# A change to a kernel

A Trainium2 kernel in Tile for eight cores. Each change is traced through the code before it is run; then its result is given, and at the end why.

## The inputs

From the reference program:

~~~python
kernel_name = 'mk_conv_preact_d2_conv_nchw512_d53f94'
~~~

The reference program's inputs, by name, type and shape, before any split over the cores:

~~~text
x: bfloat16 [2, 512, 64, 64]
L0_conv_ln_w: bfloat16 [512]
L0_conv_ln_b: bfloat16 [512]
L0_conv_in_proj_w: bfloat16 [2048, 512]
L0_conv_conv_w: bfloat16 [1024, 4]
L0_conv_conv_b: bfloat16 [1024]
L0_conv_x_proj_w: bfloat16 [64, 1024]
L0_conv_dt_proj_w: bfloat16 [1024, 32]
L0_conv_dt_proj_b: bfloat16 [1024]
L0_conv_A_log: bfloat16 [1024, 16]
L0_conv_D_skip: bfloat16 [1024]
L0_conv_out_proj_w: bfloat16 [512, 1024]
L1_conv_w_qkv: bfloat16 [1536, 512]
L1_conv_w_out: bfloat16 [512, 512]
L1_conv_b_out: bfloat16 [512]
~~~

## The kernel

This version passes the check below. Parts that the changes do not touch are left out, as marked.

~~~python
import concourse.bass as bass
import concourse.tile as tile
from contextlib import ExitStack
from concourse import mybir
from concourse.libnrt import PhysicalAddress, get_dma_mask_from_physical, logical_to_physical_core_id
from concourse.kernels.custom_comms.mesh import (
    tile_mesh_allgather_device,
    tile_mesh_alltoall_device,
)
BF = mybir.dt.bfloat16
F32 = mybir.dt.float32
H16 = mybir.dt.float16
# ... lines 13 to 20 left out
T = 512
NCH = L // T
N = 16
NP = N // 2
CH = [(0, 2), (2, 2), (4, 2), (6, 2)]
def input_shard_spec():
    return {}
def kernel(tc, ins, outs):
    nc = tc.nc
    PE, V, S, G, SP = nc.tensor, nc.vector, nc.scalar, nc.gpsimd, nc.sync
    with tc.manual_schedule(engines={mybir.EngineType.Activation}):
        body(tc, nc, PE, V, S, G, SP, ins, outs)
def body(tc, nc, PE, V, S, G, SP, ins, outs):
# ... lines 34 to 37 left out
    d0 = (pid % 4) * 256
    pidv = nc.vector.partition_id()
    b4 = (pidv // 4) * 4
    def P0(n):
        return ins["L0_conv_" + n]
    def P1(n):
        return ins["L1_conv_" + n]
    with ExitStack() as top:
        cst = top.enter_context(tc.sbuf_pool(name="cst", bufs=1))
        misc = top.enter_context(tc.psum_pool(name="misc", bufs=2))
        dram = top.enter_context(tc.tile_pool(name="dram", bufs=2, space=bass.MemoryType.DRAM))
        alt = {"pool": None, "i": 0}
        def mps(shape, dt=F32):
            if alt["pool"] is not None:
                alt["i"] += 1
                if alt["i"] % 2:
                    return alt["pool"].tile(shape, dt, tag=alt["tag"], name="m")
            return misc.tile(shape, dt, tag="m", name="m")
        def ctile(shape, dt, name):
            return cst.tile(shape, dt, name=name)
        def rsqrt_eps(dst, src, tmp, eps):
            V.tensor_scalar(tmp, src, 0.0, eps, ALU.max, ALU.add)
            G.tensor_tensor(dst, tmp, mhalf[:, 0:dst.shape[-1]], ALU.pow)
        def lnexp():
            S.preload_act_table_set("natural_log_exp_and_others")
        lnexp()
        late = {}
        bo = ctile([128, 4], F32, "bo")
        eps5 = 1e-5
        mhalf = ctile([128, 8], F32, "mhalf")
        ident = ctile([128, 128], BF, "ident")
        identh = ctile([128, 128], H16, "identh")
        gm = ctile([128, 128], F32, "gm")
        lp = top.enter_context(tc.sbuf_pool(name="late", bufs=1, side="right"))
        x2 = lp.tile([128, 4, 2, T], BF, name="x2")
        pro_st = ExitStack()
        pro = pro_st.enter_context(tc.sbuf_pool(name="pro", bufs=1, side="right"))
        with ExitStack() as ph1:
            big = ph1.enter_context(tc.sbuf_pool(name="big", bufs=1))
            ck = ph1.enter_context(tc.sbuf_pool(name="ck", bufs=2))
            wk = ph1.enter_context(tc.sbuf_pool(name="wk", bufs=3))
            scs = ExitStack()
            sc = scs.enter_context(tc.sbuf_pool(name="sc", bufs=1))
            psb = scs.enter_context(tc.psum_pool(name="psb", bufs=2))
            psy = scs.enter_context(tc.psum_pool(name="psy", bufs=1))
            ddr = ph1.enter_context(tc.tile_pool(name="ddr", bufs=1, space=bass.MemoryType.DRAM))
            alt["pool"] = psb
            alt["tag"] = "bp"
            def bt(shape, dt, name):
                return big.tile(shape, dt, name=name)
            xst = [ck.tile([128, 4, T], BF, name="xst", tag="xq", bufs=3) for _ in range(2)]
            xsv = x[bass.ds(bidx, 1), :, bass.ds((pid % 4) * 16, 16), :].rearrange("b (g p) h w -> p (b g) (h w)", p=128)
            for i in range(2):
                for hf in range(2):
                    SP.dma_start(out=xst[i][:, 2 * hf:2 * hf + 2, :], in_=xsv[:, 2 * hf:2 * hf + 2, i * T:(i + 1) * T])
            xv = x[bass.ds(bidx, 1), :, :, :].rearrange("b (g p) h w -> p (b g) (h w)", p=128)
            state = {p: {} for p in range(NCH)}
            st_c = {c: {} for c in range(len(CH))}
            def load(p, pool=None):
                if pool is None:
                    xc = ck.tile([128, 4, T], BF, name="xc", tag="xc")
                else:
                    xc = sc.tile([128, 4, T], BF, name="xcp", tag="cbc", bufs=8)
# ... lines 101 to 108 stand in the diff
            V.memset(wsel[:, bass.ds(b4, 4)], 1.0)
            V.memset(mhalf[:], -0.5)
            V.memset(ident[:], 1.0)
            G.affine_select(out=ident[:], in_=ident[:], pattern=[[-1, 128]], compare_op=ALU.is_equal,
                            fill=0.0, base=0, channel_multiplier=1)
            V.memset(gm[:], 1.0 / 16.0)
            G.affine_select(out=gm[:], in_=gm[:], pattern=[[-16, 8], [0, 16]], compare_op=ALU.is_ge,
                            fill=0.0, base=0, channel_multiplier=1)
            G.affine_select(out=gm[:], in_=gm[:], pattern=[[16, 8], [0, 16]], compare_op=ALU.is_ge,
                            fill=0.0, base=15, channel_multiplier=-1)
            o512 = pro.tile([128, 128], F32, name="o512")
            V.memset(o512[:], 1.0 / 512.0)
            onesh = bt([128, 128], H16, "onesh")
            V.memset(onesh[:], 1.0)
            hlast = bt([128, 2, N], BF, "hlast")
            V.memset(hlast[:], 0.0)
            wdt = pro.tile([128, 2, 128], BF, name="wdt")
# ... lines 126 to 135 stand in the diff
            junk = psb.tile([128, T], F32, name="junk", tag="bp")
            s3h = bt([128, 2, 2], F32, "s3h")
            for i in range(2):
                for cb in range(3):
                    V.bn_stats(bst1[:, cb, i, :], xst[i][:, cb, :])
                S.activation(junk[:], xst[i][:, 3, :], AF.Copy, accum_out=s3h[:, 0, i:i + 1])
                S.activation(junk[:], xst[i][:, 3, :], AF.Square, accum_out=s3h[:, 1, i:i + 1])
            for cb in range(3):
                V.bn_aggr(mv1[:, cb, :], bst1[:, cb, :, :])
            sq1 = bt([128, 3], F32, "sq1")
            V.tensor_mul(sq1[:], mv1[:, :, 0], mv1[:, :, 0])
            V.tensor_copy(stq[:, 0, 0:3], mv1[:, :, 0])
            V.tensor_add(stq[:, 1, 0:3], mv1[:, :, 1], sq1[:])
            s3 = bt([128, 2], F32, "s3")
            V.tensor_add(s3[:], s3h[:, :, 0], s3h[:, :, 1])
            V.tensor_scalar(stq[:, :, 3], s3[:], 1.0 / 1024, None, ALU.mult)
            sta1 = pro.tile([128, 8, 8], F32, name="sta1")
# ... lines 153 to 181 stand in the diff
            dgd = [ddr.tile([128 * 2049], H16, name=f"dgd{j}") for j in range(NP)]
            def zero(j):
                SP.dma_start(out=dgd[j][0:128 * 2048].rearrange("(p f) -> p f", f=2048), in_=zt[:].rearrange("p a b c -> p (a b c)"))
            for j in range(2, NP):
# ... lines 186 to 194 stand in the diff
                    PE.transpose(ps[0:s_.shape[1], i * 128:i * 128 + s_.shape[0]], s_, ident[0:s_.shape[0], 0:s_.shape[0]])
                for dst, sl in dst_list:
                    if eng == "v":
                        V.tensor_copy(dst, ps[sl])
                    else:
                        S.activation(dst, ps[sl], AF.Copy)
            warmer = {"ps": psy.tile([128, 2 * T], F32, name="y"), "mm": (ident, xst[0])}
            def warm(n):
                ps = warmer["ps"] if "ps" in warmer else misc.tile([128, T], F32, tag="m", name="m")
                lhs, rhs = warmer["mm"]
                for _ in range(n):
                    PE.matmul(ps[:, 0:T], lhs[:], rhs[:, 0, :], start=True, stop=True)
            wT = pro.tile([128, 4, 512], BF, name="wT")
            wxpT = bt([128, 2, 64], H16, "wxpT")
            wdtT = bt([128, 2, 128], H16, "wdtT")
            A = alog
            cdg = bt([128, 2, 4, 128], H16, "cdg")
            ddg = bt([128, 2, 128], H16, "ddg")
# ... lines 213 to 234 stand in the diff
                else:
                    xq = sc.tile([128, 4, T], BF, name="xqp", tag="cbc", bufs=8)
                xc = state[p]["xc"]
                if eng == "v":
                    V.tensor_mul(xq[:], xc[:], xc[:])
                elif eng == "g":
                    G.tensor_tensor(xq[:], xc[:], xc[:], ALU.mult)
                else:
# ... lines 243 to 249 stand in the diff
            V.tensor_reduce(out=st4[:], in_=st8[:].rearrange("p r f -> p f r"), axis=AX.X, op=ALU.add)
            gps = mps([128, 8])
            PE.matmul(gps[:], gm[:], st4[:], start=True, stop=True)
            warm(5)
            mE = bt([128, 8], F32, "mE")
            V.tensor_scalar(mE[:], gps[:], 0.25, None, ALU.mult)
            m2 = bt([128, 4], F32, "m2")
            V.tensor_mul(m2[:], mE[:, 0:4], mE[:, 0:4])
            var = bt([128, 4], F32, "var")
            V.tensor_sub(var[:], mE[:, 4:8], m2[:])
# ... lines 260 to 265 stand in the diff
            PE.matmul(ops[:], o512[:], oo[:], start=True, stop=True)
            scc = bt([128, 4, 3], BF, "scc")
            V.tensor_scalar(scc[:, :, 0], sg, 1.0 / 512, None, ALU.mult)
            V.scalar_tensor_tensor(scc[:, :, 1], sg, 2.0 / 512, oo[:, 0:4], ALU.mult, ALU.mult)
            V.scalar_tensor_tensor(scc[:, :, 2], sg, 1.0 / 512, sg, ALU.mult, ALU.mult)
            O12 = bt([128, 3], F32, "O12")
            V.tensor_reduce(out=O12[:], in_=ops[:].rearrange("p (a b) -> p a b", a=3), axis=AX.X, op=ALU.add)
            isb = bt([128, 1], F32, "isb")
            V.reciprocal(isb[:], O12[:, 2:3])
# ... lines 275 to 302 stand in the diff
                for tb in range(4):
                    for cb in range(4):
                        PE.matmul(ps[:, tb, 0:2], xc[:, cb, tb * 128:(tb + 1) * 128], scc[:, cb, 0:2], start=cb == 0, stop=cb == 3)
                    for cb in range(4):
                        PE.matmul(ps[:, tb, 2:3], xq[:, cb, tb * 128:(tb + 1) * 128], scc[:, cb, 2:3], start=cb == 0, stop=cb == 3)
                state[p]["lps"] = ps
            def ln_d(p):
                ps = state[p]["lps"]
                ts = wk.tile([128, 4, 4], F32, name="ts", bufs=4)
                mu, e2, nv = ts[:, 0, :], ts[:, 1, :], ts[:, 2, :]
                V.tensor_reduce(out=e2, in_=ps[:, :, 1:3], axis=AX.X, op=ALU.add)
                V.tensor_scalar(mu, ps[:, :, 0], O12[:, 0:1], None, ALU.add)
                V.scalar_tensor_tensor(nv, mu, -1.0, mu, ALU.mult, ALU.mult)
                V.scalar_tensor_tensor(nv, e2, O12[:, 1:2], nv, ALU.add, ALU.add)
                V.tensor_scalar(nv, nv, 0.0, eps5, ALU.max, ALU.add)
# ... lines 318 to 332 stand in the diff
                rp = mps([128, T])
                PE.matmul(rp[:], onesh[:], dgr[:].rearrange("p a b -> p (a b)"), start=True, stop=True)
                rwp = mps([2, T])
                for tb in range(4):
                    PE.matmul(rwp[:, tb * 128:(tb + 1) * 128], rr2[:, tb, :], identh[:], start=True, stop=True)
                def e():
                    rb = ck.tile([128, T], H16, name="rb", bufs=2)
                    S.activation(rb[:], rp[:], AF.Copy)
                    rw = rwt[p % 2]
                    S.activation(rw[0:2, :], rwp[:], AF.Copy)
                    state[p].update(rb=rb, rw=rw)
                return e
            def mkxr(p, parts=1):
                xr = ck.tile([128, 4, T], H16, name="xr", tag="xq", bufs=3)
                w_ = 4 // parts
                for i in range(0, 4, w_):
                    V.tensor_tensor(xr[:, i:i + w_, :], state[p]["xc"][:, i:i + w_, :],
                                    state[p]["rb"][:].unsqueeze(1).to_broadcast([128, w_, T]), ALU.mult)
                state[p].update(xr=xr)
            def inproj(p, o):
                s_ = state[p]
                q = mps([128, T])
                for cb in range(4):
                    PE.matmul(q[:], wTs[:, cb, o * 128:(o + 1) * 128], s_["xr"][:, cb, :], start=cb == 0, stop=False)
                PE.matmul(q[:], c12[:, o * 128:(o + 1) * 128], s_["rw"][:], start=False, stop=True)
                return q
            def cstart(c):
                s_ = st_c[c]
                s_["xs"] = ck.tile([128, 2, 2 * T], H16, name="xs", tag="xs")
                s_["zs"] = ck.tile([128, 2, 2 * T], H16, name="zs", tag="zs")
            ev = {}
            def mkxin(p):
                xi = ck.tile([128, 2, T + 3], H16, name="xin")
                if p == 0:
                    V.memset(xi[:, :, 0:3], 0.0)
                else:
                    S.activation(xi[:, :, 0:3], state[p - 1]["xin"][:, :, T:T + 3], AF.Copy)
# ... lines 370 to 379 stand in the diff
                for j in range(4):
                    PE.matmul(q[:], cdg[:, k, j, :], xi[:, k, j:j + T], start=j == 0, stop=j == 3)
                return lambda: S.activation(st_c[c]["xs"][:, k, i * T:(i + 1) * T], q[:], fn, bias=cb_[:, k:k + 1])
            def silu_x(c):
                W = CH[c][1] * T
                for k in range(2):
                    t_ = st_c[c]["xs"]
                    S.activation(t_[:, k, 0:W], t_[:, k, 0:W], AF.Silu)
            def silu_z(c):
                W = CH[c][1] * T
                for k in range(2):
                    t_ = st_c[c]["zs"]
                    S.activation(t_[:, k, 0:W], t_[:, k, 0:W], AF.Silu)
            def xproj(c, i):
                s_ = st_c[c]
                if i == 0:
                    s_["xd"] = ck.tile([64, 2 * T], H16, name="xd", tag="sm", bufs=2)
                xs = s_["xs"]
                q = mps([64, T])
                for k in range(2):
                    PE.matmul(q[:], wxpT[:, k, :], xs[:, k, i * T:(i + 1) * T], start=k == 0, stop=k == 1)
                def e():
                    S.activation(s_["xd"][:, i * T:(i + 1) * T], q[:], AF.Copy)
                    if c == 0:
                        xgather(c, i, i + 1)
                    elif i == CH[c][1] - 1:
                        xgather(c, 0, i + 1)
                return e
            def xgather(c, i0, i1):
                s_ = st_c[c]
                cs = slice(i0 * T, i1 * T)
                agd = dram.tile([8, 64, (i1 - i0) * T], H16, name=f"agd{i1 - i0}")
                tile_mesh_allgather_device(tc, agd[:], s_["xd"][:, cs], "R p c -> S R p c", replica_groups=RG, stream="xd")
                if i0 == 0:
                    s_["pd"] = ck.tile([128, 2, 2 * T], H16, name="pd", bufs=1)
                SP.dma_start(out=s_["pd"][:, :, cs],
                             in_=agd[bass.ds(bidx * 4, 4), :, :].rearrange("(j r) p c -> (r p) j c", j=2))
            def bmm(c):
                np_ = CH[c][1]
                s_ = st_c[c]
                pd = s_["pd"]
                q = mps([128, 8, N])
                for tb in range(4 * np_):
# ... lines 423 to 428 stand in the diff
                s_ = st_c[c]
                pd = s_["pd"]
                if i == 0:
                    s_["cc"] = ck.tile([N, 2 * T], BF, name="cc", tag="sm", bufs=2)
                q = mps([N, T])
                for j in range(2):
                    PE.matmul(q[:], selC[:], pd[:, j, i * T:(i + 1) * T], start=j == 0, stop=j == 1)
                def e():
                    if c == 0:
                        V.tensor_copy(s_["cc"][:, i * T:(i + 1) * T], q[:])
                    else:
                        S.activation(s_["cc"][:, i * T:(i + 1) * T], q[:], AF.Copy)
                    if i == np_ - 1:
                        s_["cd"] = dram.tile([N, 2 * T], BF, name="cd")
                        SP.dma_start(out=s_["cd"][:, 0:np_ * T], in_=s_["cc"][:, 0:np_ * T])
                return e
            def dtmm(c, k, i, fn=AF.Identity):
                s_ = st_c[c]
                if i == 0:
                    s_.setdefault("delta", []).append(ck.tile([128, 2 * T], F32, name="delta", tag="delta", bufs=3))
                q = mps([128, T])
                for j in range(2):
                    PE.matmul(q[:], wdtT[:, k, :], s_["pd"][:, j, i * T:(i + 1) * T], start=j == 0, stop=j == 1)
                return lambda: S.activation(s_["delta"][k][:, i * T:(i + 1) * T], q[:], fn, bias=dtb[:, k:k + 1])
            def splus(c):
                W = CH[c][1] * T
                for k in range(2):
                    d_ = st_c[c]["delta"][k]
                    S.activation(d_[:, 0:W], d_[:, 0:W], AF.Softplus)
                lnexp()
            def mkdu(c, k, eng=None, i=None):
                s_ = st_c[c]
                W = CH[c][1] * T
                if i is not None:
                    if i == 0:
                        s_["du"] = [ck.tile([128, 2 * T], H16, name="du", tag="sm", bufs=2)]
                    cs = slice(i * T, (i + 1) * T)
                    V.tensor_tensor(s_["du"][k][:, cs], s_["delta"][k][:, cs], s_["xs"][:, k, cs], ALU.mult)
                    return
                du = ck.tile([128, 2 * T], H16, name="du", tag="sm", bufs=2)
                (eng or V).tensor_tensor(du[:, 0:W], s_["delta"][k][:, 0:W], s_["xs"][:, k, 0:W], ALU.mult)
                s_.setdefault("du", []).append(du)
            def mkduT(c, k, eng="s"):
                s_ = st_c[c]
                np_ = CH[c][1]
                du = s_["du"][k]
                pt = mps([128, 8, 128], H16)
                for tb in range(4 * np_):
                    PE.transpose(pt[:, tb, :], du[:, tb * 128:(tb + 1) * 128], identh[:])
                def e():
                    duT = ck.tile([128, 8, 128], H16, name="duT", bufs=3)
                    if eng == "v":
                        V.tensor_copy(duT[:, 0:4 * np_, :], pt[:, 0:4 * np_, :])
                    else:
                        S.activation(duT[:, 0:4 * np_, :], pt[:, 0:4 * np_, :], AF.Copy)
                    s_.setdefault("duT", []).append(duT)
                return e
            def bcl(c, j, direct=False):
                p0, np_ = CH[c]
                s_ = st_c[c]
                W = np_ * T
                tb = 4 * np_
                dg = sc.tile([128, 2, 8, 128], H16, name="dg", bufs=8)
                if direct:
                    for i in range(2):
                        n = 2 * j + i
                        G.affine_select(out=dg[:, i, 0:tb, :], in_=s_["bT"][:, 0:tb, n:n + 1].to_broadcast([128, tb, 128]),
                                        pattern=[[0, tb], [1, 128]], compare_op=ALU.is_equal, fill=0.0, base=0,
                                        channel_multiplier=-1)
                else:
                    dv = dgd[j][:].rearrange("(p f) -> p f", f=2049)[:, 0:2048].rearrange("p (i t f) -> p i t f", i=2, f=128)[:, :, 0:tb, 0]
                    for i in range(2):
                        SP.dma_start(out=dv[:, i, :], in_=s_["bT"][:, 0:tb, 2 * j + i])
# ... lines 502 to 510 left out
            def flush():
                c, k, n, g_ = pend.pop(0)
                np_ = CH[c][1]
# ... lines 514 to 522 left out
            def gate(c, k):
                np_ = CH[c][1]
                s_ = st_c[c]
                W = np_ * T
# ... lines 527 to 532 left out
            def main(c, hooks):
                np_ = CH[c][1]
                s_ = st_c[c]
                W = np_ * T
                for st in range(2 * N):
# ... lines 538 to 542 left out
                    dg = s_["dg"][n // 2]
# ... lines 544 to 559 left out
            def xoload(c):
                p0, np_ = CH[c]
# ... lines 562 to 568 left out
            def post(c, b, oh):
                p0, np_ = CH[c]
                ya, xo = st_c[c]["ya"], st_c[c]["xo"]
                woT = late["woT"]
                W = np_ * 64
# ... lines 574 to 583 left out
            def open_late():
# ... lines 585 to 587 left out
                lq = ph1.enter_context(tc.sbuf_pool(name="lq", bufs=1, side="right", reuse_waits="tile"))
# ... lines 589 to 603 left out
            def w2tr(j, cb):
                if cb == 0:
                    late["w2", j] = ck.tile([128, 4, 512], H16, name="w2T", tag="xq", bufs=3) if j < 3 else \
                        ck.tile([128, 4, 512], H16, name="w2T", tag="pd", bufs=1)
# ... lines 608 to 611 left out
            def early_stats():
                for i in range(8):
                    src = x2[:, i % 4, i // 4, 0:CH[-1][0] * 64]
                    S.activation(jk[:, 0:CH[-1][0] * 64], src, AF.Copy, accum_out=so[:, 0, i:i + 1])
                    S.activation(jk[:, 0:CH[-1][0] * 64], src, AF.Square, accum_out=so[:, 1, i:i + 1])
            def phase2():
                w2 = ph1.enter_context(tc.sbuf_pool(name="w2", bufs=1, reuse_waits="tile"))
# ... lines 619 to 632 left out
                c, np_, W = NC_ - 1, CH[-1][1], CH[-1][1] * 64
# ... lines 634 to 753 left out
                def ipart(b):
# ... lines 755 to 760 left out
                    for r_ in range(8):
                        PE.matmul(p[:].rearrange("p a b -> p (a b)"), ident[:], cxv[:, r_, 0:256], start=r_ == 0, stop=r_ == 7)
                    for h in range(2):
                        ps_ = slice(h * 64, h * 64 + 64)
                        V.tensor_tensor(bd[b][ps_, :, h * 64:h * 64 + 64], p[ps_, :, :],
                                        rs[ps_, :].unsqueeze(2).to_broadcast([64, 4, 64]), ALU.mult)
                def opart(b):
                    oh = w2.tile([128, 4, T], H16, name="oh", tag=f"xn{b}")
                    for o in range(4):
                        p = qps([128, T])
                        PE.matmul(p[:], bd[b][:, o, :], B[b]["qs"][:, o, :], start=True, stop=True)
                        S.activation(oh[:, o, :], p[:], AF.Copy)
                    B[b]["oh"] = oh
                def ypart(b):
                    oh = B[b]["oh"]
                    yf[b] = ck.tile([128, 4, T], BF, name="yf", tag="xs")
                    for o in range(4):
                        p = qps([128, T])
                        for cb in range(4):
                            PE.matmul(p[:], wo2T[:, cb, o * 128:(o + 1) * 128], oh[:, cb, :], start=cb == 0, stop=cb == 3)
                        V.scalar_tensor_tensor(yf[b][:, o, :], p[:], bo[:, o:o + 1], x2[:, o, b, :], ALU.add, ALU.add)
                def send(cc, b):
                    fb = fin[4 * b:4 * b + 4]
                    for arm in tc.SwitchCoreId([mybir.EngineType.Pool, mybir.EngineType.SP, mybir.EngineType.DVE]):
# ... lines 785 to 791 left out
                        else:
# ... lines 793 to 795 left out
                            for o in range(4):
                                cc.wait_inc(cc.sems[4 * b + o], inc, acquire=[fb[o][:]])
                                for hf in range(2):
                                    st = stg[(8 * b + 2 * o + hf) % len(stg)]
                                    cs = slice(hf * 256, hf * 256 + 256)
                                    V.tensor_copy(st[:, :, 0, :], yf[b][:, o, cs].rearrange("p (c f) -> p c f", f=64))
                                    V.tensor_copy(st[:, :, 1:8, :], fb[o][:, 1:8, cs].rearrange("p r (c f) -> p c r f", f=64))
                                    SP.dma_start(out=ov[:, o, b, hf * 2048:hf * 2048 + 2048], in_=st[:].rearrange("p c r f -> p (c r f)"))
# ... lines 804 to 817 left out
                opart(0)
                cpart(1)
                cgather(1)
                with tc.collective(replica_groups=RG, shared_outs=[f_[:] for f_ in fin], sems=8) as cc:
                    ypart(0)
                    ipart(1)
                    send(cc, 0)
                    qpart(1)
                    opart(1)
                    ypart(1)
                    send(cc, 1)
            ov = out[:, :, :, :].rearrange("b (g p) h w -> p g b (h w)", p=128)
# ... lines 830 to 889 stand in the diff
                bcl(0, j)
            pst.close()
            open_late()
            NC_ = len(CH)
            with tc.manual_schedule(engines={mybir.EngineType.PE, mybir.EngineType.DVE}):
                for c in range(NC_):
                    hooks, first = {}, {}
                    def at(s_, f, *a):
                        hooks.setdefault(s_, []).append(lambda: f(*a))
                    def unit(s_, f, *a, lag=1):
                        box = []
# ... lines 901 to 903 left out
                    at(3, mkdu, c, 1, G)
                    unit(6, mkduT, c, 1)
                    if d < NC_:
# ... lines 907 to 909 left out
                        for i in range(nq):
                            q = q0 + i
                            at(i, mkxr, q)
                            at(2 + 2 * i, mkxin, q)
                            for o in range(2):
                                unit(2 + 2 * i + o, xin, q, o)
                                unit(6 + 2 * i + o, conv, d, i, o)
                                unit(11 + 4 * i + o, zin, d, i, o, lag=2 - o)
                        at(12, silu_x, d)
                        at(12, lnexp)
                        for i in range(nq):
                            unit(13 + i, xproj, d, i)
                        unit(19 + w, bmm, d)
                        for i in range(nq):
                            unit(20 + w + i, cmm, d, i)
# ... lines 925 to 933 left out
                        unit(30, mkduT, d, 0)
                    if e < NC_:
                        r0, nr = CH[e]
                        for i in range(nr):
                            r_ = r0 + i
                            at(2 + i, load, r_)
                            at(14 + 4 * i, square, r_, "s")
                            at(17 + 3 * i, ln_a, r_)
                            at(18 + 3 * i, ln_d, r_)
                            at(26 + w, ln_e, r_)
                            unit(29 + i, ln_c, r_)
# ... lines 945 to 953 left out
                    if c == NC_ - 1:
                        warmer["mm"] = None
                        for j in range(4):
                            at(8 * j - 8 if j > 1 else 0, w2load, j)
                            for cb in range(4):
                                unit(3 + 7 * j + cb, w2tr, j, cb)
                        for st_ in range(28, 2 * N):
                            at(st_, lambda: warmer.update(mm=(identh, late["w2", 0])))
# ... lines 962 to 973 left out
~~~

## The check

Each version is built for the chip and then run in the instruction-level simulator with its race detector on. The run must end, and the outputs must be finite and agree with the reference within bounds. A version can fail by a data race, a semaphore race, a deadlock, NaN or inf, wrong values, a read of memory that it has not written, or a refusal by the build. The simulator fills memory that was never written with NaN and refuses most reads of bytes that still belong to an earlier tile. Tile gives a tile its slot at its first write; tiles of one tag take their slots in the order in which the code first writes them, while other ready work may be reordered; a deadlock over slots is found when the kernel is built. The race detector takes semaphore waits and drains, with what follows from them, as order. Queue order serves between TensorE's matmuls and transposes, except in the row-tile case below; on another engine it does not order a compute instruction's write after an earlier compute instruction's read, whatever the distance. It also counts as data races, when nothing orders them, two engines on one PSUM bank and 32-partition quadrant, reads included; two matmuls from different row tiles of one tiling mode into one bank and quadrant; and two Pool instructions in which different Q7 cores both read or both write the same 16 partitions, the cores being counted from each operand's start partition. A wait on an engine's compute instruction covers its earlier compute instructions. Most reads of SBUF or PSUM bytes last written under another tensor's name are refused, padding included.

## Change 1, to the kernel above

~~~diff
--- before.py
+++ after.py
@@ -101,8 +101,18 @@
                 SP.dma_start(out=xc[:], in_=xv[:, :, p * T:(p + 1) * T])
                 state[p]["xc"] = xc
             pst = ExitStack()
-            pst.enter_context(tc.manual_schedule(engines={mybir.EngineType.PE, mybir.EngineType.DVE, mybir.EngineType.SP}))
+            pst.enter_context(tc.manual_schedule(engines={mybir.EngineType.PE, mybir.EngineType.DVE, mybir.EngineType.SP, mybir.EngineType.Pool}))
+            def loadb(src, shape, name):
+                t = bt(shape, BF, name + "_b")
+                SP.dma_start(out=t[:], in_=src)
+                return t, bt(shape, F32, name)
+            alog_b, alog = loadb(P0("A_log")[bass.ds(d0, 256), :].rearrange("(k p) n -> p k n", p=128), [128, 2, N], "alog")
             load(0)
+            lnw_b, lnw = loadb(P0("ln_w")[:].rearrange("(g p) -> p g", p=128), [128, 4], "lnw")
+            lnb_b = bt([128, 4], BF, "lnb_b")
+            SP.dma_start(out=lnb_b[:], in_=P0("ln_b")[:].rearrange("(g p) -> p g", p=128))
+            cw_b, cw = loadb(P0("conv_w")[bass.ds(d0, 256), :].rearrange("(k p) n -> p k n", p=128), [128, 2, 4], "cw")
+            cb_b, cb_ = loadb(P0("conv_b")[bass.ds(d0, 256)].rearrange("(k p) -> p k", p=128), [128, 2], "cbias")
             load(1)
             wsel = pro.tile([128, 8], F32, name="wsel")
             V.memset(wsel[:], 0.0)
@@ -126,10 +136,12 @@
             V.memset(wdt[:], 0.0)
             rwt = [bt([128, T], H16, f"rw{i}") for i in range(2)]
             c12 = bt([128, 512], H16, "c12")
+            zt = sc.tile([128, 2, 8, 128], H16, name="zt", tag="dg", bufs=8)
+            G.memset(zt[:], 0.0)
             for t_ in rwt + [c12]:
-                V.memset(t_[:], 0.0)
-            zt = sc.tile([128, 2, 8, 128], H16, name="zt", tag="dg", bufs=8)
-            V.memset(zt[:], 0.0)
+                G.memset(t_[:], 0.0)
+            for t_ in rwt:
+                G.memset(t_[0:3, :], 1.0)
             stq = bt([128, 2, 4], F32, "stq")
             bst1 = pro.tile([128, 3, 2, 6], F32, name="bst1")
             mv1 = pro.tile([128, 3, 2], F32, name="mv1")
@@ -153,29 +165,19 @@
             tile_mesh_allgather_device(tc, sta1[:], stq[:].rearrange("p a b -> p (a b)"), "R p f -> S p R f", replica_groups=RG)
             hold = ddr.tile([128 * 8], F32, name="hold")
             SP.dma_start(out=hold[:].rearrange("(p f) -> p f", p=128), in_=stq[:].rearrange("p a b -> p (a b)"))
-            def loadb(src, shape, name):
-                t = bt(shape, BF, name + "_b")
-                SP.dma_start(out=t[:], in_=src)
-                return t, bt(shape, F32, name)
             wsrc = ck.tile([128, 4, 512], BF, name="wsrc", tag="xq", bufs=3)
             SP.dma_start(out=wsrc[:, 0:2, :],
                          in_=P0("in_proj_w")[bass.ds(d0, 256), :].rearrange("(k p) c -> p k c", p=128))
             SP.dma_start(out=wsrc[:, 2:4, :],
                          in_=P0("in_proj_w")[bass.ds(d0 + 1024, 256), :].rearrange("(k p) c -> p k c", p=128))
-            lnw_b, lnw = loadb(P0("ln_w")[:].rearrange("(g p) -> p g", p=128), [128, 4], "lnw")
-            lnb_b = bt([128, 4], BF, "lnb_b")
-            SP.dma_start(out=lnb_b[:], in_=P0("ln_b")[:].rearrange("(g p) -> p g", p=128))
             wxp = pro.tile([64, 256], BF, name="wxp")
             SP.dma_start(out=wxp[:], in_=P0("x_proj_w")[:, bass.ds(d0, 256)])
             for q in range(2):
                 SP.dma_start(out=wdt[:, :, q * 64:q * 64 + 32],
                              in_=P0("dt_proj_w")[bass.ds(d0, 256), :].rearrange("(k p) r -> p k r", p=128))
-            cw_b, cw = loadb(P0("conv_w")[bass.ds(d0, 256), :].rearrange("(k p) n -> p k n", p=128), [128, 2, 4], "cw")
-            cb_b, cb_ = loadb(P0("conv_b")[bass.ds(d0, 256)].rearrange("(k p) -> p k", p=128), [128, 2], "cbias")
             load(2, sc)
             load(3, sc)
             dtb_b, dtb = loadb(P0("dt_proj_b")[bass.ds(d0, 256)].rearrange("(k p) -> p k", p=128), [128, 2], "dtb")
-            alog_b, alog = loadb(P0("A_log")[bass.ds(d0, 256), :].rearrange("(k p) n -> p k n", p=128), [128, 2, N], "alog")
             dsk_b, dsk = loadb(P0("D_skip")[bass.ds(d0, 256)].rearrange("(k p) -> p k", p=128), [128, 2], "dsk")
             bob = bt([128, 4], BF, "bob")
             SP.dma_start(out=bob[:], in_=P1("b_out")[:].rearrange("(g p) -> p g", p=128))
@@ -186,9 +188,7 @@
                 zero(j)
             V.tensor_copy(identh[:], ident[:])
             selB = bt([128, N], H16, "selB")
-            V.tensor_add(selB[:], ident[:, 32:48], ident[:, 96:112])
             selC = bt([128, N], H16, "selC")
-            V.tensor_add(selC[:], ident[:, 48:64], ident[:, 112:128])
             def transpose_to(dst_list, src_list, eng):
                 ps = mps([128, 128 * len(src_list)], BF)
                 for i, s_ in enumerate(src_list):
@@ -213,22 +213,23 @@
             def wtrans(cb):
                 transpose_to([(wT[:, cb, :], (slice(None), slice(0, 512)))],
                              [wsrc[:, o, cb * 128:(cb + 1) * 128] for o in range(4)], "s")
-            def small_weights():
+            def conv_weights():
                 V.tensor_copy(cw[:], cw_b[:])
                 V.tensor_copy(cb_[:], cb_b[:])
                 for k in range(2):
+                    for j in range(4):
+                        S.activation(cdg[:, k, j, :], ident[:], AF.Copy, scale=cw[:, k, j:j + 1])
+            def proj_weights():
+                for k in range(2):
                     transpose_to([(wxpT[:, k, :], (slice(None), slice(0, 64)))], [wxp[:, k * 128:(k + 1) * 128]], "v")
                 for k in range(2):
-                    for j in range(4):
-                        V.tensor_scalar(cdg[:, k, j, :], ident[:], cw[:, k, j:j + 1], None, ALU.mult)
-                for k in range(2):
                     transpose_to([(wdtT[:, k, :], (slice(None), slice(0, 128)))], [wdt[:, k, :]], "v")
+            def small_weights():
                 V.tensor_copy(dtb[:], dtb_b[:])
-                V.tensor_copy(alog[:], alog_b[:])
                 V.tensor_copy(dsk[:], dsk_b[:])
                 V.tensor_copy(bo[:], bob[:])
                 for k in range(2):
-                    V.tensor_scalar(ddg[:, k, :], ident[:], dsk[:, k:k + 1], None, ALU.mult)
+                    S.activation(ddg[:, k, :], ident[:], AF.Copy, scale=dsk[:, k:k + 1])
             def square(p, eng, pool=None):
                 if pool is None:
                     xq = ck.tile([128, 4, T], BF, name="xq", tag="xq", bufs=3)
@@ -243,7 +244,13 @@
                     S.activation(xq[:], xc[:], AF.Square)
                 state[p]["xq"] = xq
             warm(10)
+            warmer["mm"] = (ident, state[0]["xc"])
             square(0, "v")
+            V.tensor_copy(alog[:], alog_b[:])
+            S.activation(A[:], alog[:], AF.Exp)
+            S.preload_act_table_set("silu_and_others")
+            V.tensor_copy(lnw[:], lnw_b[:])
+            conv_weights()
             st8 = pro.tile([128, 8, 8], F32, name="st8")
             V.tensor_tensor(st8[:], sta1[:], wsel[:].unsqueeze(2).to_broadcast([128, 8, 8]), ALU.mult)
             st4 = bt([128, 8], F32, "st4")
@@ -260,6 +267,8 @@
             oo = bt([128, 12], F32, "oo")
             sg = oo[:, 8:12]
             rsqrt_eps(sg, var[:], var[:], eps5)
+            square(1, "v")
+            V.tensor_scalar(A[:], A[:], -1.0, None, ALU.mult)
             V.scalar_tensor_tensor(oo[:, 0:4], mE[:, 0:4], -1.0, sg, ALU.mult, ALU.mult)
             V.tensor_mul(oo[:, 4:8], oo[:, 0:4], oo[:, 0:4])
             ops = mps([128, 12])
@@ -275,28 +284,20 @@
             isb2 = bt([128, 1], F32, "isb2")
             V.tensor_mul(isb2[:], isb[:], isb[:])
             lws = bt([128, 4], F32, "lws")
-            l2 = bt([128, 4, 2], BF, "l2")
+            l2 = bt([128, 4, 3], BF, "l2")
             wTs = big.tile([128, 4, 512], H16, name="wTs", tag="wTs")
-            c3 = bt([128, 4], F32, "c3")
-            def wscale():
-                V.tensor_copy(lnw[:], lnw_b[:])
-                V.scalar_tensor_tensor(lws[:], lnw[:], isb[:], sg, ALU.mult, ALU.mult)
-                for cb in range(4):
-                    wtrans(cb)
-                    V.tensor_scalar(wTs[:, cb, :], wT[:, cb, :], lws[:, cb:cb + 1], None, ALU.mult)
+            def wprep():
                 V.tensor_scalar(l2[:, :, 0], lnw[:], -1.0, None, ALU.mult)
                 V.tensor_mul(l2[:, :, 1], lnw[:], oo[:, 0:4])
+                V.tensor_scalar(l2[:, :, 2], lnb_b[:], O12[:, 2:3], None, ALU.mult)
+            def wscale():
+                for cb in range(4):
+                    V.tensor_scalar(wTs[:, cb, :], wT[:, cb, :], lws[:, cb:cb + 1], None, ALU.mult)
             def wconst():
-                c12p = mps([2, 512])
+                c12p = mps([3, 512])
                 for cb in range(4):
                     PE.matmul(c12p[:], l2[:, cb, :], wT[:, cb, :], start=cb == 0, stop=cb == 3)
-                S.activation(c12[0:2, :], c12p[:], AF.Copy, scale=isb[0:2, :])
-                c3p = mps([128, 4])
-                for o in range(4):
-                    for cb in range(4):
-                        PE.matmul(c3p[:, o:o + 1], wT[:, cb, o * 128:(o + 1) * 128], lnb_b[:, cb:cb + 1],
-                                  start=cb == 0, stop=cb == 3)
-                S.activation(c3[:], c3p[:], AF.Copy)
+                S.activation(c12[0:3, :], c12p[:], AF.Copy, scale=isb[0:3, :])
             def ln_a(p):
                 xc, xq = state[p]["xc"], state[p]["xq"]
                 ps = mps([128, 4, 3])
@@ -318,15 +319,16 @@
                 V.tensor_scalar(nv, nv, isb2[:], None, ALU.mult)
                 G.tensor_tensor(ts[:, 3, :], nv, mhalf[:, 0:4], ALU.pow)
                 state[p]["ts"] = ts
-            def ln_e(p):
+            def ln_e(p, E=None):
+                E = E or V
                 ts = state[p]["ts"]
                 mu, r = ts[:, 0, :], ts[:, 3, :]
                 rr2 = wk.tile([128, 4, 2], H16, name="rr2", bufs=4)
-                V.tensor_mul(rr2[:, :, 0], mu, r)
-                V.tensor_copy(rr2[:, :, 1], r)
                 dgr = wk.tile([128, 4, 128], H16, name="dgr", bufs=2)
                 for tb in range(4):
-                    V.tensor_scalar(dgr[:, tb, :], identh[:], r[:, tb:tb + 1], None, ALU.mult)
+                    E.tensor_scalar(dgr[:, tb, :], identh[:], r[:, tb:tb + 1], None, ALU.mult)
+                E.tensor_tensor(rr2[:, :, 0], mu, r, ALU.mult)
+                E.tensor_copy(rr2[:, :, 1], r)
                 state[p].update(rr2=rr2, dgr=dgr)
             def ln_c(p):
                 rr2, dgr = state[p]["rr2"], state[p]["dgr"]
@@ -370,10 +372,10 @@
                 state[p]["xin"] = xi
             def xin(p, o):
                 q = inproj(p, o)
-                return lambda: S.activation(state[p]["xin"][:, o, 3:3 + T], q[:], AF.Identity, bias=c3[:, o:o + 1])
-            def zin(c, i, k, fn=AF.Identity):
+                return lambda: S.activation(state[p]["xin"][:, o, 3:3 + T], q[:], AF.Copy)
+            def zin(c, i, k, fn=AF.Copy):
                 q = inproj(CH[c][0] + i, 2 + k)
-                return lambda: S.activation(st_c[c]["zs"][:, k, i * T:(i + 1) * T], q[:], fn, bias=c3[:, 2 + k:3 + k])
+                return lambda: S.activation(st_c[c]["zs"][:, k, i * T:(i + 1) * T], q[:], fn)
             def conv(c, i, k, fn=AF.Identity):
                 xi = state[CH[c][0] + i]["xin"]
                 q = mps([128, T])
@@ -423,6 +425,8 @@
                     for j in range(2):
                         PE.matmul(q[:, tb, :], pd[:, j, tb * 128:(tb + 1) * 128], selB[:], start=j == 0, stop=j == 1)
                 s_["bT"] = ck.tile([128, 8, N], H16, name="bT", bufs=1)
+                if c == 0:
+                    return lambda: V.tensor_copy(s_["bT"][:, 0:4 * np_, :], q[:, 0:4 * np_, :])
                 return lambda: S.activation(s_["bT"][:, 0:4 * np_, :], q[:, 0:4 * np_, :], AF.Copy)
             def cmm(c, i):
                 np_ = CH[c][1]
@@ -830,60 +834,78 @@
             def now(f):
                 f()
             ln_a(0)
+            ln_a(1)
             ln_d(0)
+            for cb in range(4):
+                wtrans(cb)
+            ln_d(1)
+            V.scalar_tensor_tensor(lws[:], lnw[:], isb[:], sg, ALU.mult, ALU.mult)
             ln_e(0)
+            wprep()
+            ln_e(1)
+            warm(2)
+            ec0 = ln_c(0)
             wscale()
-            now(ln_c(0))
-            square(1, "v")
+            now(ec0)
             wconst()
-            ln_a(1)
             mkxr(0, 2)
-            ln_d(1)
-            ln_e(1)
+            now(ln_c(1))
+            mkxr(1, 2)
             mkxin(0)
             cstart(0)
-            xin0 = [xin(0, 0)]
-            now(xin0[0])
-            now(ln_c(1))
-            mkxr(1)
-            now(xin(0, 1))
-            small_weights()
-            S.activation(A[:], alog[:], AF.Exp)
-            S.preload_act_table_set("silu_and_others")
-            V.tensor_scalar(A[:], A[:], -1.0, None, ALU.mult)
+            for o in range(2):
+                now(xin(0, o))
+            proj_weights()
+            V.tensor_add(selB[:], ident[:, 32:48], ident[:, 96:112])
+            V.tensor_add(selC[:], ident[:, 48:64], ident[:, 112:128])
             mkxin(1)
             for o in range(2):
                 now(xin(1, o))
+            small_weights()
             square(2, "v", sc)
             square(3, "v", sc)
-            for i in range(2):
-                for k in range(2):
-                    now(conv(0, i, k, AF.Silu))
-                now(xproj(0, i))
-            for i in range(2):
-                for k in range(2):
-                    now(zin(0, i, k, AF.Silu))
+            now(conv(0, 0, 0, AF.Silu))
+            now(conv(0, 0, 1, AF.Silu))
+            now(conv(0, 1, 0, AF.Silu))
+            now(xproj(0, 0))
+            now(conv(0, 1, 1, AF.Silu))
+            ln_a(2)
+            now(xproj(0, 1))
+            ln_a(3)
+            ln_d(2)
+            ln_d(3)
+            ln_e(2)
+            ln_e(3)
+            for k in range(2):
+                now(zin(0, 0, k, AF.Silu))
+            now(ln_c(2))
+            for k in range(2):
+                now(zin(0, 1, k, AF.Silu))
+            now(ln_c(3))
+            S.preload_act_table_set("softplus")
             for j in range(2):
                 zero(j)
-            for p in (2, 3):
-                ln_a(p)
-                ln_d(p)
-                ln_e(p)
-            for p in (2, 3):
-                now(ln_c(p))
-            S.preload_act_table_set("softplus")
             warm(6)
+            now(cmm(0, 0))
             for k in range(2):
                 now(dtmm(0, k, 0, AF.Softplus))
             mkdu(0, 0, i=0)
+            pt0 = mps([128, 8, 128], H16)
+            duT0 = ck.tile([128, 8, 128], H16, name="duT", bufs=3)
+            st_c[0]["duT"] = [duT0]
+            def half_duT(i):
+                for tb in range(4 * i, 4 * i + 4):
+                    PE.transpose(pt0[:, tb, :], st_c[0]["du"][0][:, tb * 128:(tb + 1) * 128], identh[:])
+                V.tensor_copy(duT0[:, 4 * i:4 * i + 4, :], pt0[:, 4 * i:4 * i + 4, :])
+            half_duT(0)
             now(bmm(0))
             now(dtmm(0, 0, 1, AF.Softplus))
             mkdu(0, 0, i=1)
-            now(cmm(0, 0))
+            ec = cmm(0, 1)
             now(dtmm(0, 1, 1, AF.Softplus))
             lnexp()
-            now(mkduT(0, 0, "v"))
-            now(cmm(0, 1))
+            half_duT(1)
+            now(ec)
             bcl(0, 0, True)
             bcl(0, 1, True)
             for j in range(2, NP):
~~~

### Trace

1. Hunks in order.
   - Hunk 1 puts Pool under manual order and moves `loadb` and the loads of `alog_b`, `lnw_b`, `lnb_b`, `cw_b`, `cb_b` earlier.
   - Hunk 2 moves the `zt`, `rwt` and `c12` memsets to Pool and sets `rwt` rows 0:3 to 1.0.
   - Hunks 3 and 4 drop the old loads and the early `selB`/`selC` adds.
   - Hunk 5 splits `small_weights` and moves `cdg`/`ddg` to ScalarE.
   - Hunks 6 and 7 swap the warm operand to `xc` of load 0 and move the `A` work and `square(1)`.
   - Hunk 8 widens `l2` to 3 columns, adds `wprep`, and drops `c3`.
   - Hunks 9 and 10 reorder `ln_e` and remove the biases.
   - Hunk 11 evacuates `bmm(0)` on V.
   - Hunk 12 reorders the prologue and splits the first du transpose in two.

2. Does the folded bias give the same number? The old code added `c3 = sum wT*lnb` at evacuation. Now `l2[:, :, 2] = lnb_b * O12[:, 2:3]`, and `S.activation(c12[0:3, :], c12p[:], AF.Copy, scale=isb[0:3, :])` multiplies by `isb`. `V.reciprocal(isb[:], O12[:, 2:3])` makes the two cancel. Row 2 of `c12` is therefore the bias row, up to bf16 and fp16 rounding. `c12p` is [3, 512] fp32, which is 2048 bytes, one bank.

3. Is row 2 of the moving operand 1.0 whenever `inproj` reads it? `G.memset(t_[0:3, :], 1.0)` follows the zero memset of the same tile, and both start at partition 0, so the same core writes those rows. `S.activation(rw[0:2, :], rwp[:], AF.Copy)` rewrites rows 0 and 1 only, for every p. Rows 3 to 127 stay zero in both operands. Row 2 keeps 1.0 through the kernel's main part, so that sum holds.

4. Are the `rwt` buffers overwritten too early? Parity p%2 gives p=0 and p=2 the same tile. The new order issues both `zin(0, 0, k)`, then `ln_c(2)`, then both `zin(0, 1, k)`, then `ln_c(3)`. The last readers of `rwt[0]` come before its rewrite, and the same goes for `rwt[1]`. `rb` has two slots, and `mkxr(0)` and `mkxr(1)` have consumed both by then.

5. Tag `xq`, 3 slots: the first writes are xst0, xst1, wsrc, xq0, xq1, xr0, xr1. `square(1, "v")` now comes before `wtrans` frees wsrc, so xq0 and xq1 must take both xst slots. Does anything still read xst0? `warm(10)` does, and `warmer["mm"] = (ident, state[0]["xc"])` stands right after it; `warm(5)` then reads xc0. So xst0 is released before V reaches `square(1)`. xr0 and xr1 come after `ln_a(0)`, `ln_a(1)` and the four `wtrans`, so slots are free.

6. That swap pins xc0 instead, in tag `xc` with two slots. Its last printed prologue read is `warm(6)`. Loads 2 and 3 use tag `cbc`, and the next `xc` write is `load(r_)` in `main`. If `main` kept warming with xc0, load 5 could starve. The body of `main` at 538-542 is left out; the printed lines show no such call there, so no fault can be rested on it.

7. PSUM slots: `mps` alternates between two pools of two slots.
   - `ln_a(0)`, `ln_a(1)` and `wtrans` 0 to 3 take a, b, a, b, a, b. The third a needs `ln_d(0)` or the first `wtrans` copy, and the third b needs `ln_d(1)` or the second copy. None of these depends on later PE work.
   - Middle trip: `ln_a(2)` and `ln_a(3)` are held in one pool, with `xproj(0, 1)` between them in the other. V frees them at `ln_d(2)` and `ln_d(3)`, which need only those matmuls.
   - Last: `pt0` is held while `bmm`, `dtmm`, `cmm(0, 1)` and `dtmm` take other, same, other, same. In pt0's pool the two `dtmm` tiles pass through its second slot, with ScalarE evacuating each. The other pool holds `ec` beside the freed `bmm` tile. No cycle.

8. The half transposes: `pt0` is 8*128 fp16, 2048 bytes. `half_duT(0)` writes tb 0 to 3 and V reads those, then `half_duT(1)` writes 4 to 7 in the same bank. PE against a V read of one bank would be a collision, but Tile serializes two engines on one bank of a tensor. These fp16 transposes overwrite and never accumulate, so cleared bits do no harm, and each 128-wide fp16 run is even. `du` half 0 is written by `mkdu(0, 0, i=0)` and half 1 by `i=1`, each before its transpose.

9. Tag `sm`, 2 slots: now xd, cc, du. `cmm(0, 0)` takes the second slot for cc, and du waits for xd. xd's readers are the two `xgather` sends, issued earlier, and `bmm` already needs their result. The later `mkdu(0, 1, G)` takes a slot after du's transposes or the `cd` store. `cmm(0, 0)` reads `pd[:, j, 0:T]`, which the first gather's DMA writes. This allocation order closes as well.

10. Pool in program order: the selects on `ident` and `gm`, memsets, first gather, the pow of `rsqrt_eps`, the pows of `ln_d(0)` and `ln_d(1)`, gather work of both `xproj`, the pows of `ln_d(2)` and `ln_d(3)`, then the `bcl` selects. If the gather occupies Pool, the pow of `ln_d(2)` waits for it, and `ln_e(2)` on V waits in turn. Do the sends wait for that V work? They need `xd`, copied by ScalarE before it, on every core alike. So this costs time only. The gather's internals are not printed.

11. First writers of moved reads:
   - `conv_weights` copies `cw` and `cb_` on V, then `cdg` on S with an fp32 [128,1] scale, long before `conv`.
   - `lnw` is copied before `lws` and `wprep`; `dtb` and `dsk` in `small_weights` before `dtmm`.
   - `selB` and `selC` are added before `bmm` and `cmm`.
   - `zt` is memset before the `zero` stores.

12. Activation tables: Exp runs while `natural_log_exp_and_others` is loaded, then the silu set. Between that and the softplus preload come Copy and Silu only. The Trainium skill says Copy sits in every set. All four `zin` Silu calls precede the softplus load, and Softplus follows it.

13. `dgr` has two slots: `ln_e(0)` and `ln_e(1)` fill both, `ln_c(0)` and `ln_c(1)` read them, and only then `ln_e(2)` writes. `ts` and `rr2` have four. SBUF loses `c3` and gains 8 bytes in `l2`, so space does not grow materially.

14. Weighing: no certain fault is found. The riskiest new access is the xq1 write into an xst slot, closed by `warmer["mm"] = (ident, state[0]["xc"])` before it. The remaining doubt is an unseen warm in `main` holding xc0, which would be a deadlock. The forecast is a pass.

Verdict before the run: it passes the check (chance of passing: 80 in 100).

### Result

The version passed the check.

## Why change 1 passed

A near version deadlocked:

~~~text
concourse.bass_interp.DeadlockException: Deadlock detected!
Tile xq_309 (needed by I-310, InstTensorTensor from kernel.py::242) is waiting for a slot of tag 'xq' (without tag= or offset=, a tile's tag is its name) of pool 'ck' (bufs=3); all of that tag's slots are held by wsrc_229, xq_283, xst_141.
If the tiles on a line above must be live at the same time, raise bufs= for their tag or give some of them another tag.
Core 0, ins I-311, InstTensorScalarPtr from kernel.py::271 deadlocked waiting for instruction I-310, InstTensorTensor from kernel.py::242 to start in instruction I-311
[cut]
~~~

From that version to this one (the hunks that bear on the fault; 13 others are left out):

~~~diff
--- before.py
+++ after.py
@@ -247,4 +245,5 @@
                 state[p]["xq"] = xq
             warm(10)
+            warmer["mm"] = (ident, state[0]["xc"])
             square(0, "v")
             V.tensor_copy(alog[:], alog_b[:])
~~~

The easiest place to break was the second `square(1, "v")`. Tag `xq` has `bufs=3`, and `square(1, "v")` now runs before `wtrans` frees `wsrc`, so `xq0` and `xq1` must take both `xst` slots. The line `warmer["mm"] = (ident, state[0]["xc"])` after `warm(10)` makes `warm(10)` the last warm-up reader of `xst[0]`.

The near version lacks that line, so `warm(5)`, `warm(2)` and `warm(6)` also read `xst[0]`. Its message has `xq_309` waiting while `wsrc_229`, `xq_283` and `xst_141` hold the slots; by the printed code `xst_141` is `xst[0]`, since `xst[1]` has no reader after the statistics. PE is in manual order, and `warm(2)` stands behind `ln_a(1)`, which reads the `xq` that `square(1, "v")` must write. The `wtrans` reads of `wsrc` stand behind `ln_a(1)` too. The reads of `xq_283` in `ln_a(0)` need `scc`, which DVE makes only after I-310. No slot can come free.

The kernel before the change kept `xst[0]` as warm operand safely, because `square(1, "v")` followed `wscale()`, whose `wtrans` calls release `wsrc`. The rule, from the message and the code: a tile keeps its slot until its last access, here a read. Tile finds this while building, so nothing reaches a chip.

The trace in hindsight. Step 5 decided it: it counted the three `xq` slots and closed on the warm operand swap, exactly what the near version lacks. It did not spell out that `warm(2)` would close the cycle through `ln_a(1)`. Step 6 rested on the left-out body of `main`; the pass settles that `xc0` starves no later load. Step 10 rested on the unprinted gather; the pass settles that the Pool order does not deadlock in the simulator.

To carry over. When a write to a slot-shared tag moves ahead of the work that frees another slot, list every later access of each tile in the tag, filler matmuls included, and check that at least one tile then holding a slot has none that waits for the new write, for a consumer of it, or for work behind either on a queue in manual order.
